# A change to a kernel

A Trainium2 kernel in Tile. Each change is traced through the code before it is run; then its result is given, and at the end why.

## The inputs

The reference program's inputs, by name, type and shape:

~~~text
x: float32 [16, 128, 512]
ctx_1024: float32 [16, 2048, 512]
L0_xattn_wq: float32 [512, 512]
L0_xattn_bq: float32 [512]
L0_xattn_wk: float32 [512, 512]
L0_xattn_bk: float32 [512]
L0_xattn_wv: float32 [512, 512]
L0_xattn_bv: float32 [512]
L0_xattn_wo: float32 [512, 512]
L0_xattn_bo: float32 [512]
L0_attn_in_proj_w: float32 [2048, 512]
L0_attn_conv_w: float32 [1024, 4]
L0_attn_conv_b: float32 [1024]
L0_attn_x_proj_w: float32 [64, 1024]
L0_attn_dt_proj_w: float32 [1024, 32]
L0_attn_dt_proj_b: float32 [1024]
L0_attn_A_log: float32 [1024, 16]
L0_attn_D: float32 [1024]
L0_attn_out_proj_w: float32 [512, 1024]
L0_attn_mlp_w1: float32 [2048, 512]
L0_attn_mlp_b1: float32 [2048]
L0_attn_mlp_w2: float32 [512, 2048]
L0_attn_mlp_b2: float32 [512]
L0_attn_norm1_w: float32 [512]
L0_ffn_cond: float32 [4, 2048, 256]
L0_ffn_mask: float32 [4, 2048]
L0_ffn_W_shared: float32 [512, 512]
L0_ffn_W_expert: float32 [512, 512]
L0_ffn_W_gate: float32 [512, 7]
L0_ffn_bias: float32 [512]
~~~

## The kernel

This version passes the check below. Parts that the changes do not touch are left out, as marked.

~~~python
from contextlib import ExitStack
import concourse.bass as bass
import concourse.tile as tile
from concourse import mybir
from concourse._compat import with_exitstack
from concourse.masks import make_identity
FP = mybir.dt.float32
AF = mybir.ActivationFunctionType
ALU = mybir.AluOpType
AX = mybir.AxisListType
PSUM = bass.MemoryType.PSUM
DRAM = bass.MemoryType.DRAM
P = 128
B, NQ, D, S = 16, 128, 512, 2048
H, HD = 16, 32
KC = D // P
SB = S // 512
DI, DS, DTR = 1024, 16, 32
EC = DI // P
DFF = 2048
FC = DFF // P
GB = 2
GT = GB * NQ
MB = 4
MT = MB * NQ
NE = 7
NH = 4
@with_exitstack
# ... lines 29 to 35 stand in the diff
    def const_in(name, shape):
        t = const.tile(shape, FP, tag=name, name=name)
        nc.gpsimd.dma_start(t, a[name])
        return t
    def row_in(pool, name):
        t = pool.tile([P, D], FP, tag=name, name=name)
        nc.gpsimd.dma_start(t, a[name].partition_broadcast(P))
        return t
    eps5 = const.tile([P, 1], FP, tag="eps5", name="eps5")
# ... lines 45 to 52 stand in the diff
    def moments(pool, dst, src):
        st = pool.tile([P, 6], FP, tag="st", name="st", bufs=4)
        nc.vector.bn_stats(st, src)
        nc.vector.bn_aggr(dst, st)
    def inv_sqrt(dst, src, eps):
        nc.scalar.activation(dst, src, AF.Sqrt, bias=eps)
        nc.vector.reciprocal(dst, dst)
    def mean_square(pool, dst, m):
# ... lines 61 to 145 stand in the diff
                        heads(ps)[:, oc, :],
                        wq[:, kc, oc * P : (oc + 1) * P],
                        xnT[:, kc, :],
                        start=(kc == 0),
                        stop=(kc == KC - 1),
                    )
            qT = pool.tile([P, KC, P], FP, tag="qT", name=f"qT{b}")
            for oc in range(KC):
                nc.scalar.activation(
                    qT[:, oc, :],
                    heads(ps)[:, oc, :],
                    AF.Identity,
                    bias=bq[:, oc : oc + 1],
# ... lines 159 to 535 stand in the diff
        ps_o = es.enter_context(tc.tile_pool(name="ps_o3", bufs=4, space=PSUM))
        ps_g = es.enter_context(tc.tile_pool(name="ps_g", bufs=1, space=PSUM))
        def fcon_in(name, shape):
            t = fcon.tile(shape, FP, tag=name, name=name)
            nc.gpsimd.dma_start(t, a[name])
            return t
        normw = row_in(fcon, "normw")
        b1 = fcon_in("b1", [P, FC])
        w2 = fcon_in("w2", [P, FC, D])
        b2 = row_in(fcon, "b2")
        wsh = fcon_in("wsh", [P, KC, D])
        wex = fcon_in("wex", [P, KC, D])
        wg = fcon_in("wg", [P, KC, NE])
        fbias = row_in(fcon, "fbias")
        ms = fcon.tile([P, B], FP, tag="ms", name="ms")
        mean_square(fcon, ms, mvz)
        inv_sqrt(rstd, ms, eps6)
        def hidden(m):
            zT = pool.tile([P, KC, MT], FP, tag="mT", name="mT", bufs=1)
            for i in range(MB):
                b = m * MB + i
                nc.vector.scalar_tensor_tensor(
                    xr[b], xr[b], rstd[:, b : b + 1], normw, ALU.mult, ALU.mult
                )
                ps = ps_w.tile([P, KC, P], FP, tag="ps", name="ps_mt")
                for kc in range(KC):
                    nc.tensor.transpose(ps[:, kc, :], xr[b][:, kc * P : (kc + 1) * P], ident)
                nc.vector.tensor_copy(zT[:, :, i * NQ : (i + 1) * NQ], ps)
            hs = []
            for fc in range(FC):
                ps = ps_w.tile([P, MT], FP, tag="ps", name="ps_h")
                for kc in range(KC):
                    nc.tensor.matmul(
                        ps,
                        w1[fc // 4][:, kc, (fc % 4) * P : (fc % 4 + 1) * P],
                        zT[:, kc, :],
# ... lines 572 to 574 left out
                t = pool.tile([P, MT], FP, tag="hs", name=f"hs{m}_{fc}", bufs=18)
                nc.scalar.activation(t, ps, AF.Gelu, bias=b1[:, fc : fc + 1])
                hs.append(t)
            return hs
        def second(m, hs):
            x1 = pool.tile([P, MB, D], FP, tag="x1", name="x1", bufs=1)
            nc.sync.dma_start(
                x1, x1d[m * MB : (m + 1) * MB].rearrange("b q d -> q b d")
            )
            mv2 = pool.tile([P, MB, 2], FP, tag="mv2", name="mv2")
            for i in range(MB):
                b = m * MB + i
                ps = ps_o.tile([P, D], FP, tag="o", name="ps_mlp")
                for fc in range(FC):
                    nc.tensor.matmul(
                        ps,
                        hs[fc][:, i * NQ : (i + 1) * NQ],
# ... lines 592 to 595 left out
                nc.gpsimd.tensor_tensor(xr[b], xr[b], b2, ALU.add)
                nc.vector.tensor_tensor(xr[b], xr[b], ps, ALU.add)
                moments(pool, mv2[:, i, :], xr[b])
            r2 = pool.tile([P, MB], FP, tag="r2", name="r2")
            mean_square(pool, r2, mv2)
            inv_sqrt(r2, r2, eps6)
            for i in range(MB):
                b = m * MB + i
                nc.vector.scalar_tensor_tensor(
                    xr[b], xr[b], r2[:, i : i + 1], normw, ALU.mult, ALU.mult
                )
                nc.vector.tensor_tensor(xr[b], xr[b], x1[:, i, :], ALU.add)
                moments(pool, mv2[:, i, :], xr[b])
            r3 = pool.tile([P, MB], FP, tag="r3", name="r3")
            inv_sqrt(r3, mv2[:, :, 1], eps5)
            return mv2, r3
        def experts(m, mv2, r3):
            pg = ps_g.tile([P, MB, NE], FP, tag="g", name="ps_g")
            fT = pool.tile([P, KC, MT], FP, tag="mT", name="fT", bufs=1)
            for i in range(MB):
                b = m * MB + i
                xf = pool.tile([P, D], FP, tag="xf", name="xf")
                nc.vector.tensor_scalar(
                    xf, xr[b], mv2[:, i, 0:1], r3[:, i : i + 1], ALU.subtract, ALU.mult
                )
                ps = ps_w.tile([P, KC, P], FP, tag="ps", name="ps_ft")
                for kc in range(KC):
                    nc.tensor.transpose(ps[:, kc, :], xf[:, kc * P : (kc + 1) * P], ident)
                nc.vector.tensor_copy(fT[:, :, i * NQ : (i + 1) * NQ], ps)
                for kc in range(KC):
                    nc.tensor.matmul(
                        pg[:, i, :],
                        fT[:, kc, i * NQ : (i + 1) * NQ],
# ... lines 629 to 633 left out
            nc.vector.tensor_reduce(gm, pg, AX.X, ALU.max)
            sc = pool.tile([P, MB, 8], FP, tag="sc", name="sc")
            nc.vector.memset(sc, 0.0)
            nc.vector.tensor_tensor(
                sc[:, :, 0:NE], pg, gm.to_broadcast([P, MB, NE]), ALU.subtract
            )
            nc.scalar.activation(sc[:, :, 0:NE], sc[:, :, 0:NE], AF.Exp)
            gs = pool.tile([P, MB, 1], FP, tag="gs", name="gs")
            nc.vector.tensor_reduce(gs, sc[:, :, 0:NE], AX.X, ALU.add)
            nc.vector.reciprocal(gs, gs)
            nc.vector.tensor_tensor(
                sc[:, :, 0:NE], sc[:, :, 0:NE], gs.to_broadcast([P, MB, NE]), ALU.mult
# ... lines 646 to 649 left out
            nc.vector.tensor_tensor(gs, top[:, :, 0:1], top[:, :, 1:2], ALU.add)
            nc.vector.reciprocal(gs, gs)
            nc.vector.tensor_tensor(
                top[:, :, 0:2], top[:, :, 0:2], gs.to_broadcast([P, MB, 2]), ALU.mult
            )
            nc.vector.tensor_tensor(gs, top[:, :, 0:1], top[:, :, 1:2], ALU.add)
            for i in range(MB):
                b = m * MB + i
                cols = slice(i * NQ, (i + 1) * NQ)
                pe = ps_o.tile([P, D], FP, tag="o", name="ps_e")
                psh = ps_o.tile([P, D], FP, tag="o", name="ps_sh")
                for ps, w in ((pe, wex), (psh, wsh)):
                    for kc in range(KC):
                        nc.tensor.matmul(
                            ps, fT[:, kc, cols], w[:, kc, :], start=(kc == 0), stop=(kc == KC - 1)
                        )
                r = pool.tile([P, D], FP, tag="res", name="res")
                nc.gpsimd.tensor_tensor(xr[b], xr[b], fbias, ALU.add)
                nc.vector.scalar_tensor_tensor(r, pe, gs[:, i, :], xr[b], ALU.mult, ALU.add)
                nc.vector.tensor_tensor(r, r, psh, ALU.add)
                nc.sync.dma_start(out[b], r)
        hs = hidden(0)
        for m in range(B // MB):
            norms = second(m, hs)
            if m + 1 < B // MB:
                hs = hidden(m + 1)
            experts(m, *norms)
def _layout(x, ctx_1024, **w):
    import numpy as np
    def rows(m):
        return m.reshape(-1, P, m.shape[1]).transpose(1, 0, 2)
    def chan(v):
        return v.reshape(-1, P).T
    def quarters(m):
        return np.stack([rows(m[:, i * 512 : (i + 1) * 512]) for i in range(4)])
    xa = {k[len("L0_xattn_") :]: v for k, v in w.items() if k.startswith("L0_xattn_")}
    sm = {k[len("L0_attn_") :]: v for k, v in w.items() if k.startswith("L0_attn_")}
# ... lines 687 to 732 left out
~~~

## The check

Each version is built for the chip and then run in the instruction-level simulator with its race detector on. The run must end, and the outputs must be finite and agree with the reference within bounds. A version can fail by a data race, a semaphore race, a deadlock, NaN or inf, wrong values, a read of memory that it has not written, or a refusal by the build. The simulator fills memory that was never written with NaN and refuses most reads of bytes that still belong to an earlier tile. Tile gives a tile its slot at its first write; tiles of one tag take their slots in the order in which the code first writes them, while other ready work may be reordered; a deadlock over slots is found when the kernel is built. The race detector takes semaphore waits and drains, with what follows from them, as order. Queue order serves between TensorE's matmuls and transposes, except in the row-tile case below; on another engine it does not order a compute instruction's write after an earlier compute instruction's read, whatever the distance. It also counts as data races, when nothing orders them, two engines on one PSUM bank and 32-partition quadrant, reads included; two matmuls from different row tiles of one tiling mode into one bank and quadrant; and two Pool instructions in which different Q7 cores both read or both write the same 16 partitions, the cores being counted from each operand's start partition. A wait on an engine's compute instruction covers its earlier compute instructions. Most reads of SBUF or PSUM bytes last written under another tensor's name are refused, padding included.

## Change 1, to the kernel above

~~~diff
--- before.py
+++ after.py
@@ -29,7 +29,6 @@
 def perceiver_layer(ctx: ExitStack, tc: tile.TileContext, a: dict, out: bass.AP):
     nc = tc.nc
     const = ctx.enter_context(tc.tile_pool(name="const", bufs=1))
-    wpool = ctx.enter_context(tc.tile_pool(name="wpool", bufs=4))
     dram = ctx.enter_context(tc.tile_pool(name="dram", bufs=1, space=DRAM))
     ident = const.tile([P, P], FP, tag="ident", name="ident")
     make_identity(nc, ident)
@@ -45,8 +44,9 @@
     nc.gpsimd.memset(eps5, 1e-5)
     eps6 = const.tile([P, 1], FP, tag="eps6", name="eps6")
     nc.gpsimd.memset(eps6, 1e-6)
-    xr = [const.tile([P, D], FP, tag=f"xr{b}", name=f"xr{b}") for b in range(B)]
     x1d = dram.tile([B, NQ, D], FP, tag="x1d", name="x1d")
+    zd = dram.tile([B, NQ, D], FP, tag="zd", name="zd")
+    bcd = dram.tile([B // GB, 2 * DS, GT], FP, tag="bcd", name="bcd")
     mv = const.tile([P, B, 2], FP, tag="mv", name="mv")
     rstd = const.tile([P, B], FP, tag="rstd", name="rstd")
     mvz = const.tile([P, B, 2], FP, tag="mvz", name="mvz")
@@ -61,85 +61,171 @@
         n = m.shape[1]
         nc.vector.tensor_tensor(dst, m[:, :, 0], m[:, :, 0], ALU.mult)
         nc.vector.tensor_tensor(dst, dst, m[:, :, 1], ALU.add)
-    def weights(name):
-        ts = []
-        for i in range(4):
-            t = wpool.tile([P, KC, 512], FP, tag="w8", name=f"{name}{i}")
-            nc.sync.dma_start(t, a[name][i])
-            ts.append(t)
-        return ts
+    def inv_sqrt_in_place(pool, dst, src, eps):
+        v = pool.tile([P, 1], FP, tag="rv", name="rv")
+        y = pool.tile([P, 1], FP, tag="ry", name="ry")
+        t = pool.tile([P, 1], FP, tag="rt", name="rt")
+        nc.vector.tensor_scalar_add(v, src, eps)
+        nc.scalar.activation(y, v, AF.Ln)
+        nc.scalar.activation(y, y, AF.Exp, scale=-0.5)
+        nc.vector.scalar_tensor_tensor(t, y, v, y, ALU.mult, ALU.mult)
+        nc.vector.tensor_scalar(t, t, -0.5, 1.5, ALU.mult, ALU.add)
+        nc.vector.tensor_tensor(dst, y, t, ALU.mult)
+    NG = B // GB
+    NU = B * SB * 4
+    LAG = 22
     with ExitStack() as es:
+        acon = es.enter_context(tc.tile_pool(name="acon", bufs=1))
         pool = es.enter_context(tc.tile_pool(name="att", bufs=2))
-        ps_s = es.enter_context(tc.tile_pool(name="ps_s", bufs=1, space=PSUM))
-        ps_w = es.enter_context(tc.tile_pool(name="ps_w", bufs=3, space=PSUM))
-        ps_a = es.enter_context(tc.tile_pool(name="ps_a", bufs=1, space=PSUM))
-        acon = es.enter_context(tc.tile_pool(name="acon", bufs=1))
+        ssm = es.enter_context(tc.tile_pool(name="ssm", bufs=2))
+        psum = es.enter_context(tc.tile_pool(name="psum", bufs=1, space=PSUM))
         es.enter_context(tc.manual_schedule())
-        bq = acon.tile([P, KC], FP, tag="bq", name="bq")
-        nc.gpsimd.dma_start(bq, a["bq"])
-        bk = acon.tile([P, KC], FP, tag="bk", name="bk")
-        nc.gpsimd.dma_start(bk, a["bk"])
-        bv = acon.tile([P, KC], FP, tag="bv", name="bv")
-        nc.gpsimd.dma_start(bv, a["bv"].rearrange("(c p) -> p c", p=P))
+        def acon_in(name, shape, src=None):
+            t = acon.tile(shape, FP, tag=name, name=name)
+            nc.gpsimd.dma_start(t, a[name] if src is None else src)
+            return t
+        banks = psum.tile([P, 4, 512], FP, tag="s", name="banks")
+        avp = psum.tile([P, 4, P], FP, tag="av", name="avp")
+        hst = psum.tile([P, NH, GT], FP, tag="h", name="hst")
+        kvp = psum.tile([P, 512], FP, tag="kv", name="kvp")
+        wk = acon.tile([P, KC, 512], FP, tag="wk", name="wk")
+        wv = acon.tile([P, KC, 512], FP, tag="wv", name="wv")
+        bq = acon_in("bq", [P, KC])
+        bk = acon_in("bk", [P, KC])
+        bv = acon_in("bv", [P, KC], a["bv"].rearrange("(c p) -> p c", p=P))
         bo = row_in(acon, "bo")
         scale = float(HD) ** -0.5
         nc.vector.tensor_scalar_mul(bq, bq, scale)
-        NU = B * SB * 4
+        ctx_t, kts, vts, qts, prs, pts, avs, stats, xts, wq_t, wo_t = ({} for _ in range(11))
+        def heads(ps):
+            return ps.rearrange("p (k q) -> p k q", q=P)
+        def load_ctx(g):
+            t = pool.tile([P, KC, 512], FP, tag="ctx", name=f"ctx{g}")
+            nc.sync.dma_start(t, a["ctxT"][g // SB, g % SB])
+            ctx_t[g] = t
+        def load_w(i, b):
+            t = pool.tile([P, KC, 512], FP, tag="wqo", name=f"wqo{i}_{b}", bufs=1)
+            nc.sync.dma_start(t, a["wqkvo"][i])
+            return t
+        def load_x(b):
+            t = pool.tile([P, D], FP, tag="x", name=f"x{b}", bufs=6)
+            nc.sync.dma_start(t, a["x"][b])
+            xts[b] = t
         def split(u):
             return u // 16, u // 4 % 4, u % 4
-        ctx_t, kts, vts, qts, pss, prs, pts, avp, avs, stats = ({} for _ in range(10))
-        def load_ctx(g):
-            t = pool.tile([P, KC, 512], FP, tag="ctx", name=f"ctx{g}", bufs=3)
-            nc.sync.dma_start(t, a["ctxT"][g // SB, g % SB])
-            ctx_t[g] = t
-        def ps_tile(name):
-            return ps_w.tile([P, 512], FP, tag="ps", name=name)
-        def heads(ps):
-            return ps.rearrange("p (k q) -> p k q", q=P)
         def k_mm(u):
-            ps = ps_tile("ps_k")
             hg = u % 4
             for kc in range(KC):
                 nc.tensor.matmul(
-                    ps,
+                    kvp,
                     wk[:, kc, hg * P : (hg + 1) * P],
                     ctx_t[u // 4][:, kc, :],
                     start=(kc == 0),
                     stop=(kc == KC - 1),
                 )
-            return ps
-        def k_out(u, ps):
+        def k_out(u):
             hg = u % 4
-            t = pool.tile([P, 512], FP, tag="kt", name=f"kt{u}", bufs=3)
-            nc.scalar.activation(t, ps, AF.Identity, bias=bk[:, hg : hg + 1])
+            t = pool.tile([P, 512], FP, tag="kt", name=f"kt{u}")
+            nc.vector.tensor_scalar(t, kvp, bk[:, hg : hg + 1], None, ALU.add)
             kts[u] = t
-        def v_mm(g, c):
-            ps = ps_tile("ps_v")
-            for kc in range(KC):
+        def v_mm(u):
+            hg = u % 4
+            for c in range(4):
+                for kc in range(KC):
+                    nc.tensor.matmul(
+                        kvp[:, c * P : (c + 1) * P],
+                        ctx_t[u // 4][:, kc, c * P : (c + 1) * P],
+                        wv[:, kc, hg * P : (hg + 1) * P],
+                        start=(kc == 0),
+                        stop=(kc == KC - 1),
+                    )
+        def v_out(u):
+            t = pool.tile([P, 512], FP, tag="v", name=f"v{u}", bufs=3)
+            nc.scalar.copy(t, kvp)
+            vts[u] = t
+        def scores(u):
+            b, sb, hg = split(u)
+            for j in range(4):
+                rows = slice(j * HD, (j + 1) * HD)
                 nc.tensor.matmul(
-                    ps,
-                    ctx_t[g][:, kc, c * P : (c + 1) * P],
-                    wv[:, kc, :],
-                    start=(kc == 0),
-                    stop=(kc == KC - 1),
-                )
-            return ps
-        def v_out(g, c, ps):
-            t = pool.tile([P, D], FP, tag="v", name=f"v{g}_{c}", bufs=9)
-            nc.vector.tensor_copy(t, ps)
-            vts[g, c] = t
-        def queries(b):
+                    banks[:, j, :], qts[b][rows, hg, :], kts[u][rows, :], start=True, stop=True
+                )
+            del kts[u]
+        def maxima(u):
+            b, sb, hg = split(u)
+            for j in (0, 2):
+                nc.vector.tensor_reduce(
+                    stats[b][0][:, sb, hg * 4 + j : hg * 4 + j + 2],
+                    banks[:, j : j + 2, :],
+                    AX.X,
+                    ALU.max,
+                    negate=True,
+                )
+        def exps(u):
+            b, sb, hg = split(u)
+            nm, sm = stats[b]
+            pr = pool.tile([P, 4, 512], FP, tag="pr", name=f"pr{u}", bufs=1)
+            for j in range(4):
+                h = hg * 4 + j
+                nc.scalar.activation(
+                    pr[:, j, :],
+                    banks[:, j, :],
+                    AF.Exp,
+                    bias=nm[:, sb, h : h + 1],
+                    accum_out=sm[:, sb, h : h + 1],
+                )
+            prs[u] = pr
+        def turn(u, i):
+            ps = heads(banks[:, i, :])
+            for j in range(4):
+                nc.tensor.transpose(ps[:, j, :], prs[u][:, j, i * P : (i + 1) * P], ident)
+            pT = pool.tile([P, 4, P], FP, tag="pT", name="pT", bufs=4)
+            if i % 2 == 0:
+                nc.vector.tensor_copy(pT, ps)
+            else:
+                nc.scalar.copy(pT, ps)
+            pts[u, i] = pT
+        def weighted(u):
+            b, sb, hg = split(u)
+            for i in range(4):
+                for j in range(4):
+                    nc.tensor.matmul(
+                        avp[j * HD : (j + 1) * HD, hg, :],
+                        vts[u][:, i * P + j * HD : i * P + (j + 1) * HD],
+                        pts[u, i][:, j, :],
+                        start=(i == 0),
+                        stop=(i == 3),
+                    )
+            for i in range(4):
+                del pts[u, i]
+            del vts[u], prs[u]
+            if hg == 3:
+                t = pool.tile([P, 4, P], FP, tag="avs", name=f"avs{b}_{sb}", bufs=5)
+                nc.scalar.copy(t, avp)
+                avs[b, sb] = t
+        def normal(b):
+            x = xts[b]
+            moments(pool, mv[:, b, :], x)
+            inv_sqrt_in_place(pool, rstd[:, b : b + 1], mv[:, b, 1:2], 1e-5)
             xn = pool.tile([P, D], FP, tag="xn", name="xn", bufs=1)
             nc.vector.tensor_scalar(
-                xn, xr[b], mv[:, b, 0:1], rstd[:, b : b + 1], ALU.subtract, ALU.mult
-            )
-            nc.gpsimd.tensor_tensor(xr[b], xr[b], bo, ALU.add)
-            ps = ps_tile("ps_xt")
+                xn, x, mv[:, b, 0:1], rstd[:, b : b + 1], ALU.subtract, ALU.mult
+            )
+            nc.gpsimd.tensor_tensor(x, x, bo, ALU.add)
+            xts[b, "n"] = xn
+            nm = pool.tile([P, SB, H], FP, tag="nm", name=f"nm{b}")
+            sm = pool.tile([P, SB, H], FP, tag="sm", name=f"sm{b}")
+            stats[b] = nm, sm
+        def turned(b, ps):
+            xn = xts.pop((b, "n"))
             for kc in range(KC):
                 nc.tensor.transpose(heads(ps)[:, kc, :], xn[:, kc * P : (kc + 1) * P], ident)
             xnT = pool.tile([P, KC, P], FP, tag="xnT", name="xnT", bufs=1)
             nc.vector.tensor_copy(xnT, heads(ps))
-            ps = ps_tile("ps_q")
+            xts[b, "t"] = xnT
+        def queries(b, ps):
+            xnT = xts.pop((b, "t"))
+            wq = wq_t.pop(b)
             for oc in range(KC):
                 for kc in range(KC):
                     nc.tensor.matmul(
@@ -159,377 +245,323 @@
                     scale=scale,
                 )
             qts[b] = qT
-            nm = pool.tile([P, SB, H], FP, tag="nm", name=f"nm{b}")
-            sm = pool.tile([P, SB, H], FP, tag="sm", name=f"sm{b}")
-            stats[b] = nm, sm
-        def scores(u):
-            b, sb, hg = split(u)
-            ps = ps_s.tile([P, 4, 512], FP, tag="s", name="ps_scores")
-            for j in range(4):
-                rows = slice(j * HD, (j + 1) * HD)
-                nc.tensor.matmul(
-                    ps[:, j, :], qts[b][rows, hg, :], kts[u][rows, :], start=True, stop=True
-                )
-            del kts[u]
-            pss[u] = ps
-        def maxima(u):
-            b, sb, hg = split(u)
-            nc.vector.tensor_reduce(
-                stats[b][0][:, sb, hg * 4 : (hg + 1) * 4], pss[u], AX.X, ALU.max, negate=True
-            )
-        def exps(u):
-            b, sb, hg = split(u)
+        def joined(b):
             nm, sm = stats[b]
-            pr = pool.tile([P, 4, 512], FP, tag="pr", name=f"pr{u}")
-            for j in range(4):
-                h = hg * 4 + j
-                nc.scalar.activation(
-                    pr[:, j, :],
-                    pss[u][:, j, :],
-                    AF.Exp,
-                    bias=nm[:, sb, h : h + 1],
-                    accum_out=sm[:, sb, h : h + 1],
-                )
-            prs[u] = pr
-            del pss[u]
-        def turn(u, i):
-            ps = ps_tile("ps_pt")
-            for j in range(4):
-                nc.tensor.transpose(
-                    heads(ps)[:, j, :], prs[u][:, j, i * P : (i + 1) * P], ident
-                )
-            pT = pool.tile([P, 4, P], FP, tag="pT", name="pT", bufs=8)
-            if i % 2 == 0:
-                nc.scalar.copy(pT, heads(ps))
-            else:
-                nc.vector.tensor_copy(pT, heads(ps))
-            pts[u, i] = pT
-        def weighted(u):
-            b, sb, hg = split(u)
-            if hg == 0:
-                avp[u // 4] = ps_a.tile([P, 4, P], FP, tag="av", name="av")
-            av = avp[u // 4]
-            for i in range(4):
-                for j in range(4):
-                    cols = slice(hg * P + j * HD, hg * P + (j + 1) * HD)
-                    nc.tensor.matmul(
-                        av[j * HD : (j + 1) * HD, hg, :],
-                        vts[u // 4, i][:, cols],
-                        pts[u, i][:, j, :],
-                        start=(i == 0),
-                        stop=(i == 3),
-                    )
-            for i in range(4):
-                del pts[u, i]
-            if hg == 3:
-                t = pool.tile([P, 4, P], FP, tag="avs", name=f"avs{b}_{sb}", bufs=6)
-                nc.scalar.copy(t, av)
-                avs[b, sb] = t
-        def joined(b):
-            nm, sm = stats.pop(b)
             lo = pool.tile([P, 1, H], FP, tag="lo", name="lo")
-            nc.vector.tensor_reduce(
-                lo.rearrange("p a h -> p (a h)"), nm.rearrange("p s h -> p h s"), AX.X, ALU.min
-            )
+            flat = lo.rearrange("p a h -> p (a h)")
+            nc.vector.tensor_reduce(flat, nm.rearrange("p s h -> p h s"), AX.X, ALU.min)
             nc.vector.tensor_tensor(nm, lo.to_broadcast([P, SB, H]), nm, ALU.subtract)
             nc.scalar.activation(nm, nm, AF.Exp)
             nc.vector.tensor_tensor(sm, sm, nm, ALU.mult)
-            nc.vector.tensor_reduce(
-                lo.rearrange("p a h -> p (a h)"), sm.rearrange("p s h -> p h s"), AX.X, ALU.add
-            )
+            nc.vector.tensor_reduce(flat, sm.rearrange("p s h -> p h s"), AX.X, ALU.add)
             nc.vector.reciprocal(lo, lo)
             nc.vector.tensor_tensor(nm, nm, lo.to_broadcast([P, SB, H]), ALU.mult)
-            fx = pool.tile([P, SB * H, HD], FP, tag="fx", name="fx", bufs=1)
-            nc.gpsimd.tensor_copy(
-                fx, nm.rearrange("p s h -> p (s h)").unsqueeze(2).to_broadcast([P, SB * H, HD])
-            )
-            return fx.rearrange("p h d -> p (h d)")
-        def factors(fx, sb):
-            ps = ps_tile("ps_f")
+        fxs = {}
+        def spread_out(b, sb):
+            fx = pool.tile([P, H, HD], FP, tag="fx", name="fx")
+            nc.gpsimd.tensor_copy(fx, stats[b][0][:, sb, :].unsqueeze(2).to_broadcast([P, H, HD]))
+            fxs[b, sb] = fx.rearrange("p h d -> p (h d)")
+        def scaled(b, sb, ps):
+            fx = fxs.pop((b, sb))
             for hg in range(4):
-                k = sb * 4 + hg
-                nc.tensor.transpose(heads(ps)[:, hg, :], fx[:, k * P : (k + 1) * P], ident)
-            return ps
-        def scaled(b, sb, ps, aT):
+                nc.tensor.transpose(heads(ps)[:, hg, :], fx[:, hg * P : (hg + 1) * P], ident)
             t = avs.pop((b, sb))
             if sb == 0:
+                aT = pool.tile([P, KC, P], FP, tag="aT", name="aT", bufs=1)
+                avs[b] = aT
                 nc.vector.tensor_tensor(aT, t, heads(ps), ALU.mult)
             else:
                 nc.vector.tensor_tensor(t, t, heads(ps), ALU.mult)
-                nc.gpsimd.tensor_tensor(aT, aT, t, ALU.add)
-        def attended(b, aT):
-            ps = ps_tile("ps_o")
+                nc.gpsimd.tensor_tensor(avs[b], avs[b], t, ALU.add)
+        def attended(b, ps):
+            aT, wo, x = avs.pop(b), wo_t.pop(b), xts[b]
             for kc in range(KC):
                 nc.tensor.matmul(
                     ps, aT[:, kc, :], wo[:, kc, :], start=(kc == 0), stop=(kc == KC - 1)
                 )
-            nc.vector.tensor_tensor(xr[b], xr[b], ps, ALU.add)
-            nc.sync.dma_start(x1d[b], xr[b])
-            moments(pool, mv[:, b, :], xr[b])
-        nc.sync.dma_start(xr[0], a["x"][0])
-        ws = []
-        for i in range(4):
-            ws.append(wpool.tile([P, KC, 512], FP, tag="w8", name=f"wqkvo{i}"))
-        wq, wk, wv, wo = ws
+            nc.vector.tensor_tensor(x, x, ps, ALU.add)
+            nc.sync.dma_start(x1d[b], x)
+            moments(pool, mv[:, b, :], x)
+            inv_sqrt_in_place(pool, rstd[:, b : b + 1], mv[:, b, 1:2], 1e-5)
+        xproj = acon_in("xproj", [P, EC, DTR + 2 * DS])
+        dtproj = acon_in("dtproj", [DTR, DI])
+        convw = acon_in("convw", [P, EC, 4])
+        convb = acon_in("convb", [P, EC])
+        dtb = acon_in("dtb", [P, EC])
+        dskip = acon_in("dskip", [P, EC])
+        aneg = acon_in("alog", [P, EC, DS])
+        zTs, xas, zss, xds, bcs, dts, wts, ysum, ys, wts_in = ({} for _ in range(10))
+        def bt(t):
+            return t.rearrange("p (b t) -> p b t", b=GB)
+        def load_win(g, i):
+            t = ssm.tile([P, KC, P], FP, tag="ws", name=f"win{g}_{i}", bufs=4)
+            nc.sync.dma_start(t, a["win"][i // 4][:, :, (i % 4) * P : (i % 4 + 1) * P])
+            wts_in[g, i] = t
+        def load_wout(g, i, ec):
+            t = ssm.tile([P, KC, P], FP, tag="ws", name=f"wout{g}_{i}_{ec}", bufs=4)
+            nc.sync.dma_start(t.rearrange("p a b -> p (a b)"), a["wout"][:, ec, :])
+            wts_in[g, i, ec] = t.rearrange("p a b -> p (a b)")
+        def normed(b):
+            x = xts[b]
+            nc.vector.tensor_scalar(
+                x, x, mv[:, b, 0:1], rstd[:, b : b + 1], ALU.subtract, ALU.mult
+            )
+        def z_turned(b, ps):
+            g, i = divmod(b, GB)
+            if i == 0:
+                zTs[g] = ssm.tile([P, KC, GT], FP, tag="zT", name=f"zT{g}", bufs=1)
+            for kc in range(KC):
+                nc.tensor.transpose(heads(ps)[:, kc, :], xts[b][:, kc * P : (kc + 1) * P], ident)
+            nc.scalar.copy(zTs[g][:, :, i * NQ : (i + 1) * NQ], heads(ps))
+        def in_proj(g, i, ps):
+            w = wts_in.pop((g, i))
+            for kc in range(KC):
+                nc.tensor.matmul(
+                    ps, w[:, kc, :], zTs[g][:, kc, :], start=(kc == 0), stop=(kc == KC - 1)
+                )
+        def x_part(g, ec, ps):
+            ps = ps[:, 0:GT]
+            in_proj(g, ec, ps)
+            t = ssm.tile([P, GT], FP, tag="xa", name=f"xa{g}_{ec}", bufs=10)
+            nc.scalar.activation(
+                t, ps, AF.Identity, bias=convb[:, ec : ec + 1], scale=convw[:, ec, 3:4]
+            )
+            for k in (2, 1, 0):
+                s = 3 - k
+                nc.vector.scalar_tensor_tensor(
+                    bt(t)[:, :, s:],
+                    bt(ps)[:, :, 0 : NQ - s],
+                    convw[:, ec, k : k + 1],
+                    bt(t)[:, :, s:],
+                    ALU.mult,
+                    ALU.add,
+                )
+            xas[g, ec] = t
+        def z_part(g, ec, ps):
+            ps = ps[:, 0:GT]
+            in_proj(g, EC + ec, ps)
+            t = ssm.tile([P, GT], FP, tag="zs", name=f"zs{g}_{ec}", bufs=16)
+            nc.scalar.copy(t, ps)
+            zss[g, ec] = t
+        def silus(g, ts):
+            for ec in range(EC):
+                nc.scalar.activation(ts[g, ec], ts[g, ec], AF.Silu)
+            nc.scalar.preload_act_table_set("natural_log_exp_and_others")
+        def x_proj(g, ps):
+            ps = ps[0 : DTR + 2 * DS, 0:GT]
+            for ec in range(EC):
+                nc.tensor.matmul(
+                    ps, xproj[:, ec, :], xas[g, ec], start=(ec == 0), stop=(ec == EC - 1)
+                )
+            xd = ssm.tile([DTR + 2 * DS, GT], FP, tag="xd", name=f"xd{g}")
+            nc.vector.tensor_copy(xd, ps)
+            nc.sync.dma_start(bcd[g], xd[DTR:, :])
+            xds[g] = xd
+        def load_bc(g, q):
+            for base in (0, DS):
+                t = ssm.tile([P, NH, GT], FP, tag="bc", name=f"bc{g}_{q}_{base}", bufs=8)
+                rows = bcd[g, base + q * NH : base + (q + 1) * NH, :]
+                nc.sync.dma_start(
+                    t.rearrange("p n t -> p (n t)"),
+                    rows.rearrange("n t -> (n t)").partition_broadcast(P),
+                )
+                bcs[g, q, base > 0] = t
+        def dt_first(g, ec, ps):
+            ps = ps[:, 0:GT]
+            nc.tensor.matmul(
+                ps, dtproj[:, ec * P : (ec + 1) * P], xds[g][0:DTR, :], start=True, stop=True
+            )
+            e = ssm.tile([P, GT], FP, tag="e", name="e", bufs=1)
+            nc.scalar.activation(e, ps, AF.Abs, bias=dtb[:, ec : ec + 1])
+            nc.scalar.activation(e, e, AF.Exp, scale=-1.0)
+            dt = ssm.tile([P, GT], FP, tag="dt", name="dt")
+            nc.vector.tensor_scalar(dt, ps, dtb[:, ec : ec + 1], 0.0, ALU.add, ALU.max)
+            u = ssm.tile([P, GT], FP, tag="u", name="u", bufs=1)
+            nc.gpsimd.tensor_scalar(u, e, 1.0, 1.0, ALU.mult, ALU.add)
+            dts[g, ec] = dt, e, u
+        def dt_second(g, ec):
+            dt, e, u = dts[g, ec]
+            nc.vector.scalar_tensor_tensor(e, u, 1.0, e, ALU.subtract, ALU.subtract)
+            nc.scalar.activation(u, u, AF.Ln)
+            nc.gpsimd.tensor_tensor(dt, dt, e, ALU.subtract)
+            nc.gpsimd.tensor_tensor(dt, dt, u, ALU.add)
+            dx = ssm.tile([P, GT], FP, tag="dx", name="dx")
+            nc.gpsimd.tensor_tensor(dx, dt, xas[g, ec], ALU.mult)
+            dts[g, ec] = dt, dx
+        def inputs(g, r):
+            ec, q = divmod(r, 4)
+            w = ssm.tile([P, NH, GT], FP, tag="w", name="w", bufs=3)
+            dx = dts[g, ec][1]
+            nc.gpsimd.tensor_tensor(
+                w, dx.unsqueeze(1).to_broadcast([P, NH, GT]), bcs[g, q, False], ALU.mult
+            )
+            wts[g, r] = w
+        def decays(g, r):
+            ec, q = divmod(r, 4)
+            dt = dts[g, ec][0]
+            nc.vector.memset(hst.rearrange("p n (b t) -> p (n b) t", b=GB)[:, :, 0:1], 0.0)
+            for i in range(NH):
+                n = q * NH + i
+                nc.scalar.activation(
+                    bt(hst[:, i, :])[:, :, 1:], bt(dt)[:, :, 1:], AF.Exp, scale=aneg[:, ec, n : n + 1]
+                )
+            if q == 0:
+                y = ssm.tile([P, GT], FP, tag="y", name="y")
+                nc.scalar.activation(y, xas[g, ec], AF.Copy, scale=dskip[:, ec : ec + 1])
+                ys[g, ec] = y
+        def scan(g, r):
+            ec, q = divmod(r, 4)
+            w = wts.pop((g, r))
+            flat = hst.rearrange("p n t -> p (n t)")
+            nc.vector.tensor_tensor_scan(
+                flat, flat, w.rearrange("p n t -> p (n t)"), 0.0, ALU.mult, ALU.add
+            )
+            nc.vector.tensor_tensor(w, hst, bcs[g, q, True], ALU.mult)
+            if q == 0:
+                s = ssm.tile([P, 2, GT], FP, tag="ysum", name="ysum", bufs=1)
+                nc.gpsimd.tensor_tensor(s, w[:, 0:2, :], w[:, 2:4, :], ALU.add)
+                ysum[g, ec] = s
+            else:
+                s = ysum[g, ec]
+                nc.gpsimd.tensor_tensor(s, s, w[:, 0:2, :], ALU.add)
+                nc.gpsimd.tensor_tensor(s, s, w[:, 2:4, :], ALU.add)
+            if q == 3:
+                y = ys.pop((g, ec))
+                nc.gpsimd.tensor_tensor(y, y, s[:, 0, :], ALU.add)
+                nc.gpsimd.tensor_tensor(y, y, s[:, 1, :], ALU.add)
+                nc.gpsimd.tensor_tensor(zss[g, ec], y, zss[g, ec], ALU.mult)
+                del ysum[g, ec], xas[g, ec], dts[g, ec]
+        def projected(g, i, ps):
+            b = g * GB + i
+            x = xts.pop(b)
+            for ec in range(EC):
+                nc.tensor.matmul(
+                    ps,
+                    zss[g, ec][:, i * NQ : (i + 1) * NQ],
+                    wts_in.pop((g, i, ec)),
+                    start=(ec == 0),
+                    stop=(ec == EC - 1),
+                )
+                if ec + 4 < EC:
+                    load_wout(g, i, ec + 4)
+            nc.vector.tensor_tensor(x, x, ps, ALU.add)
+            moments(pool, mvz[:, b, :], x)
+            nc.sync.dma_start(zd[b], x)
+        early, late, loads = ({} for _ in range(3))
+        def put(where, u, f):
+            where.setdefault(u, []).append(f)
+        for b in range(B):
+            s = 16 * b
+            if b:
+                put(loads, s - 11, lambda b=b: load_x(b))
+                put(loads, s - 8, lambda b=b: wq_t.update({b: load_w(0, b)}))
+                put(early, s - 6, lambda b=b: normal(b))
+                put(late, s - 5, lambda ps, b=b: turned(b, ps))
+                put(late, s - 4, lambda ps, b=b: queries(b, ps))
+            e = s + 16
+            put(loads, e - 2, lambda b=b: wo_t.update({b: load_w(3, b)}))
+            put(early, e + 1, lambda b=b: joined(b))
+            for sb in range(SB):
+                put(early, e + 1 + sb, lambda b=b, sb=sb: spread_out(b, sb))
+                put(late, e + 2 + sb, lambda ps, b=b, sb=sb: scaled(b, sb, ps))
+            put(late, e + 6, lambda ps, b=b: attended(b, ps))
+            put(early, e + 7, lambda b=b: normed(b))
+            put(late, e + 8, lambda ps, b=b: z_turned(b, ps))
+        for g in range(NG):
+            p = 32 * (g + 1)
+            for ec in range(EC):
+                put(loads, p + 7 + ec, lambda g=g, ec=ec: load_win(g, ec))
+                put(loads, p + 7 + ec, lambda g=g, ec=ec: load_win(g, EC + ec))
+                put(late, p + 9 + ec, lambda ps, g=g, ec=ec: x_part(g, ec, ps))
+                put(late, p + 9 + ec, lambda ps, g=g, ec=ec: z_part(g, ec, ps))
+            put(early, p + 17, lambda g=g: silus(g, xas))
+            put(late, p + 18, lambda ps, g=g: x_proj(g, ps))
+            for q in range(4):
+                put(loads, p + 19 + q, lambda g=g, q=q: load_bc(g, q))
+            put(early, p + 19, lambda g=g: silus(g, zss))
+            s = p + LAG
+            for ec in range(EC):
+                put(late, s - 3 + 4 * ec, lambda ps, g=g, ec=ec: dt_first(g, ec, ps))
+                put(early, s - 2 + 4 * ec, lambda g=g, ec=ec: dt_second(g, ec))
+            for i in range(GB):
+                for ec in range(4):
+                    put(loads, s + 32 + 2 * i, lambda g=g, i=i, ec=ec: load_wout(g, i, ec))
+                put(late, s + 33 + 2 * i, lambda ps, g=g, i=i: projected(g, i, ps))
+        load_x(0)
         nc.sync.dma_start(wk, a["wqkvo"][1])
         load_ctx(0)
         nc.sync.dma_start(wv, a["wqkvo"][2])
-        nc.sync.dma_start(wq, a["wqkvo"][0])
-        load_ctx(1)
-        nc.sync.dma_start(wo, a["wqkvo"][3])
-        for b in range(1, B):
-            nc.sync.dma_start(xr[b], a["x"][b])
-        k_out(0, k_mm(0))
-        for c in range(4):
-            v_out(0, c, v_mm(0, c))
-        moments(pool, mv[:, 0, :], xr[0])
-        inv_sqrt(rstd[:, 0:1], mv[:, 0:1, 1], eps5)
-        bvx = pool.tile([P, KC, P], FP, tag="fx", name="bvx", bufs=1)
+        wo = load_w(3, -1)
+        nc.scalar.preload_act_table_set("natural_log_exp_and_others")
+        nc.scalar.activation(aneg, aneg, AF.Exp)
+        nc.vector.tensor_scalar_mul(aneg, aneg, -1.0)
+        bvx = pool.tile([P, KC, P], FP, tag="fx", name="bvx")
         nc.vector.tensor_copy(bvx, bv.unsqueeze(2).to_broadcast([P, KC, P]))
-        ps = ps_tile("ps_b")
+        k_mm(0)
+        k_out(0)
+        v_mm(0)
+        v_out(0)
+        ps = banks[:, 0, :]
         for kc in range(KC):
             nc.tensor.matmul(ps, bvx[:, kc, :], wo[:, kc, :], start=(kc == 0), stop=(kc == KC - 1))
         nc.vector.tensor_tensor(bo, bo, ps, ALU.add)
-        queries(0)
-        for b in range(1, B):
-            moments(pool, mv[:, b, :], xr[b])
-        inv_sqrt(rstd[:, 1:], mv[:, 1:, 1], eps5)
-        joint = None
-        for u in range(NU + 7):
-            at = u % 16
-            live, prev = u < NU, 1 <= u <= NU
-            if live and u % 4 == 0 and u // 4 + 2 < B * SB:
+        wq_t[0] = load_w(0, 0)
+        load_ctx(1)
+        normal(0)
+        turned(0, banks[:, 1, :])
+        queries(0, banks[:, 2, :])
+        last = 32 * NG + LAG + 32 + 4
+        for u in range(last):
+            live = u < NU
+            for f in loads.get(u, ()):
+                f()
+            if u % 4 == 3 and u // 4 + 2 < B * SB:
                 load_ctx(u // 4 + 2)
             if live:
                 scores(u)
-            if 2 <= u < NU + 2:
-                weighted(u - 2)
+            if 1 <= u <= NU:
+                weighted(u - 1)
             if live:
                 maxima(u)
-            if prev:
-                turn(u - 1, 0)
-                turn(u - 1, 1)
             if u + 1 < NU:
-                ps = k_mm(u + 1)
+                k_mm(u + 1)
+            for f in early.get(u, ()):
+                f()
             if live:
                 exps(u)
             if u + 1 < NU:
-                k_out(u + 1, ps)
-            if prev:
-                turn(u - 1, 2)
-                turn(u - 1, 3)
-            if live and u // 4 + 1 < B * SB:
-                v_out(u // 4 + 1, u % 4, v_mm(u // 4 + 1, u % 4))
-            done = u // 16 - 1
-            if done >= 0:
-                if at == 1:
-                    joint = joined(done)
-                    aT = pool.tile([P, KC, P], FP, tag="aT", name="aT", bufs=1)
-                elif at in (2, 3, 4, 5):
-                    scaled(done, at - 2, factors(joint, at - 2), aT)
-                elif at == 6:
-                    attended(done, aT)
-            if at == 12 and u // 16 + 1 < B:
-                queries(u // 16 + 1)
-    win = weights("win")
+                k_out(u + 1)
+            if live:
+                for i in range(4):
+                    turn(u, i)
+            g, r = divmod(u - 32 - LAG, 32)
+            scans = 0 <= g < NG
+            if scans:
+                decays(g, r)
+            for i, f in enumerate(late.get(u, ())):
+                f(banks[:, i % 4, :])
+            if u + 1 < NU:
+                v_mm(u + 1)
+            if scans:
+                scan(g, r)
+            g, r = divmod(u + 1 - 32 - LAG, 32)
+            if 0 <= g < NG:
+                inputs(g, r)
+            if u + 1 < NU:
+                v_out(u + 1)
     with ExitStack() as es:
-        pool = es.enter_context(tc.tile_pool(name="ssm", bufs=2))
-        mcon = es.enter_context(tc.tile_pool(name="mcon", bufs=1))
-        ps_w = es.enter_context(tc.tile_pool(name="ps_w2", bufs=3, space=PSUM))
-        ps_h = es.enter_context(tc.tile_pool(name="ps_h", bufs=2, space=PSUM))
-        ps_y = es.enter_context(tc.tile_pool(name="ps_y", bufs=1, space=PSUM))
-        def mcon_in(name, shape):
-            t = mcon.tile(shape, FP, tag=name, name=name)
-            nc.gpsimd.dma_start(t, a[name])
-            return t
-        xproj = mcon_in("xproj", [P, EC, DTR + 2 * DS])
-        dtproj = mcon_in("dtproj", [DTR, DI])
-        convw = mcon_in("convw", [P, EC, 4])
-        convb = mcon_in("convb", [P, EC])
-        dtb = mcon_in("dtb", [P, EC])
-        dskip = mcon_in("dskip", [P, EC])
-        aneg = mcon_in("alog", [P, EC, DS])
-        wout = mcon_in("wout", [P, EC, D])
-        nc.scalar.activation(aneg, aneg, AF.Exp)
-        nc.vector.tensor_scalar_mul(aneg, aneg, -1.0)
-        sel = mcon.tile([DTR + 2 * DS, 2 * DS, P], FP, tag="sel", name="sel")
-        nc.vector.tensor_copy(
-            sel,
-            ident[0 : DTR + 2 * DS, DTR : DTR + 2 * DS]
-            .unsqueeze(2)
-            .to_broadcast([DTR + 2 * DS, 2 * DS, P]),
-        )
-        inv_sqrt(rstd, mv[:, :, 1], eps5)
-        def bt(t):
-            return t.rearrange("p (b t) -> p b t", b=GB)
-        def project(g):
-            zT = pool.tile([P, KC, GT], FP, tag="zT", name="zT", bufs=1)
-            xa, zs = [], []
-            xd = pool.tile([DTR + 2 * DS, GT], FP, tag="xd", name="xd")
-            def normed(i):
-                b = g * GB + i
-                nc.vector.tensor_scalar(
-                    xr[b], xr[b], mv[:, b, 0:1], rstd[:, b : b + 1], ALU.subtract, ALU.mult
-                )
-                ps = ps_w.tile([P, KC, P], FP, tag="ps", name="ps_zt")
-                for kc in range(KC):
-                    nc.tensor.transpose(ps[:, kc, :], xr[b][:, kc * P : (kc + 1) * P], ident)
-                nc.scalar.copy(zT[:, :, i * NQ : (i + 1) * NQ], ps)
-            def in_proj(ec):
-                ps = ps_w.tile([P, GT], FP, tag="ps", name="ps_in")
-                for kc in range(KC):
-                    nc.tensor.matmul(
-                        ps,
-                        win[ec // 4][:, kc, (ec % 4) * P : (ec % 4 + 1) * P],
-                        zT[:, kc, :],
-                        start=(kc == 0),
-                        stop=(kc == KC - 1),
-                    )
-                return ps
-            def x_part(ec):
-                ps = in_proj(ec)
-                xp = pool.tile([P, GB, NQ + 3], FP, tag="xp", name="xp")
-                nc.gpsimd.memset(xp[:, :, 0:3], 0.0)
-                nc.scalar.copy(xp[:, :, 3:], bt(ps))
-                t = pool.tile([P, GT], FP, tag="xa", name=f"xa{g}_{ec}", bufs=16)
-                nc.vector.tensor_scalar(
-                    bt(t), xp[:, :, 0:NQ], convw[:, ec, 0:1], convb[:, ec : ec + 1], ALU.mult, ALU.add
-                )
-                for k in range(1, 4):
-                    nc.vector.scalar_tensor_tensor(
-                        bt(t), xp[:, :, k : k + NQ], convw[:, ec, k : k + 1], bt(t), ALU.mult, ALU.add
-                    )
-                xa.append(t)
-            def z_part(ec):
-                t = pool.tile([P, GT], FP, tag="zs", name=f"zs{g}_{ec}", bufs=16)
-                nc.scalar.copy(t, in_proj(EC + ec))
-                zs.append(t)
-            def silus():
-                for t in xa + zs:
-                    nc.scalar.activation(t, t, AF.Silu)
-                nc.scalar.preload_act_table_set("natural_log_exp_and_others")
-                ps = ps_w.tile([DTR + 2 * DS, GT], FP, tag="ps", name="ps_xp")
-                for ec in range(EC):
-                    nc.tensor.matmul(
-                        ps, xproj[:, ec, :], xa[ec], start=(ec == 0), stop=(ec == EC - 1)
-                    )
-                nc.vector.tensor_copy(xd, ps)
-            units = [lambda i=i: normed(i) for i in range(GB)]
-            units += [lambda ec=ec: x_part(ec) for ec in range(EC)]
-            units += [lambda ec=ec: z_part(ec) for ec in range(EC)]
-            units += [silus]
-            return units, xa, zs, xd
-        def spread(g, xd, q):
-            both = []
-            for base in (0, DS):
-                t = pool.tile([P, NH, GT], FP, tag="bc", name=f"bc{g}_{q}_{base}", bufs=8)
-                for i in range(0, NH, 2):
-                    ps = ps_w.tile([P, 2, GT], FP, tag="ps", name="ps_bc")
-                    for k in range(2):
-                        nc.tensor.matmul(
-                            ps[:, k, :],
-                            sel[:, base + q * NH + i + k, :],
-                            xd,
-                            start=True,
-                            stop=True,
-                        )
-                    nc.scalar.copy(t[:, i : i + 2, :], ps)
-                both.append(t)
-            return both
-        def steps(xd, xa, ec):
-            ps = ps_w.tile([P, GT], FP, tag="ps", name="ps_dt")
-            nc.tensor.matmul(
-                ps, dtproj[:, ec * P : (ec + 1) * P], xd[0:DTR, :], start=True, stop=True
-            )
-            e = pool.tile([P, GT], FP, tag="e", name="e")
-            nc.scalar.activation(e, ps, AF.Abs, bias=dtb[:, ec : ec + 1])
-            nc.scalar.activation(e, e, AF.Exp, scale=-1.0)
-            dt = pool.tile([P, GT], FP, tag="dt", name="dt")
-            nc.vector.tensor_scalar(dt, ps, dtb[:, ec : ec + 1], 0.0, ALU.add, ALU.max)
-            u = pool.tile([P, GT], FP, tag="u", name="u")
-            nc.vector.tensor_scalar_add(u, e, 1.0)
-            nc.vector.scalar_tensor_tensor(e, u, 1.0, e, ALU.subtract, ALU.subtract)
-            nc.gpsimd.tensor_tensor(dt, dt, e, ALU.subtract)
-            nc.scalar.activation(u, u, AF.Ln)
-            nc.gpsimd.tensor_tensor(dt, dt, u, ALU.add)
-            dx = pool.tile([P, GT], FP, tag="dx", name="dx")
-            nc.gpsimd.tensor_tensor(dx, dt, xa[ec], ALU.mult)
-            return dt, dx
-        def scan(dt, dx, xa, zs, bc, ec, after):
-            py = ps_y.tile([P, GT], FP, tag="y", name="ps_y")
-            for q in range(DS // NH):
-                h = ps_h.tile([P, NH, GT], FP, tag="h", name="ps_h")
-                flat = h.rearrange("p n t -> p (n t)")
-                nc.vector.memset(
-                    h.rearrange("p n (b t) -> p (n b) t", b=GB)[:, :, 0:1], 0.0
-                )
-                for i in range(NH):
-                    n = q * NH + i
-                    nc.scalar.activation(
-                        bt(h[:, i, :])[:, :, 1:], bt(dt)[:, :, 1:], AF.Exp, scale=aneg[:, ec, n : n + 1]
-                    )
-                w = pool.tile([P, NH, GT], FP, tag="w", name="w", bufs=4)
-                nc.gpsimd.tensor_tensor(
-                    w, dx.unsqueeze(1).to_broadcast([P, NH, GT]), bc[q][0], ALU.mult
-                )
-                wf = w.rearrange("p n t -> p (n t)")
-                nc.vector.tensor_tensor_scan(flat, flat, wf, 0.0, ALU.mult, ALU.add)
-                nc.vector.tensor_tensor(w, h, bc[q][1], ALU.mult)
-                for i in range(NH):
-                    n = q * NH + i
-                    nc.tensor.matmul(
-                        py, ident, w[:, i, :], start=(n == 0), stop=(n == DS - 1)
-                    )
-                after(q)
-            t = pool.tile([P, GT], FP, tag="yt", name="yt")
-            nc.vector.scalar_tensor_tensor(
-                t, xa[ec], dskip[:, ec : ec + 1], py, ALU.mult, ALU.add
-            )
-            nc.vector.tensor_tensor(zs[ec], t, zs[ec], ALU.mult)
-        def projected(g, zs, i):
-            b = g * GB + i
-            ps = ps_w.tile([P, D], FP, tag="ps", name="ps_out")
-            for ec in range(EC):
-                nc.tensor.matmul(
-                    ps,
-                    zs[ec][:, i * NQ : (i + 1) * NQ],
-                    wout[:, ec, :],
-                    start=(ec == 0),
-                    stop=(ec == EC - 1),
-                )
-            nc.vector.tensor_tensor(xr[b], xr[b], ps, ALU.add)
-            moments(pool, mvz[:, b, :], xr[b])
-        NG = B // GB
-        left = []
-        es.enter_context(tc.manual_schedule(engines={mybir.EngineType.Activation}))
-        units, xa, zs, xd = project(0)
-        for unit in units:
-            unit()
-        bc = [spread(0, xd, q) for q in range(DS // NH)]
-        cur = steps(xd, xa, 0)
-        for g in range(NG):
-            units, nxa, nzs, nxd = project(g + 1) if g + 1 < NG else ([], None, None, None)
-            units = left + units
-            nbc = []
-            for ec in range(EC):
-                n = -(-len(units) // (EC - 1))
-                for unit in units[ec * n : (ec + 1) * n]:
-                    unit()
-                if ec + 1 < EC:
-                    nxt = steps(xd, xa, ec + 1)
-                elif g + 1 < NG:
-                    nxt = steps(nxd, nxa, 0)
-                def after(q):
-                    if ec == EC - 1 and g + 1 < NG:
-                        nbc.append(spread(g + 1, nxd, q))
-                scan(*cur, xa, zs, bc, ec, after)
-                cur = nxt
-            left = [lambda g=g, zs=zs, i=i: projected(g, zs, i) for i in range(GB)]
-            xa, zs, xd, bc = nxa, nzs, nxd, nbc
-        for unit in left:
-            unit()
-    w1 = weights("w1")
-    with ExitStack() as es:
+        wpool = es.enter_context(tc.tile_pool(name="wpool", bufs=4))
+        w1 = []
+        for i in range(4):
+            t = wpool.tile([P, KC, 512], FP, tag="w8", name=f"w1{i}")
+            nc.sync.dma_start(t, a["w1"][i])
+            w1.append(t)
+        xpool = es.enter_context(tc.tile_pool(name="xpool", bufs=1))
+        xr = []
+        for b in range(B):
+            t = xpool.tile([P, D], FP, tag=f"xr{b}", name=f"xr{b}")
+            nc.sync.dma_start(t, zd[b])
+            xr.append(t)
         pool = es.enter_context(tc.tile_pool(name="ffn", bufs=2))
         fcon = es.enter_context(tc.tile_pool(name="fcon", bufs=1))
         ps_w = es.enter_context(tc.tile_pool(name="ps_w3", bufs=3, space=PSUM))
~~~

### Trace

1. Inventory, in diff order.
 - Top: `wpool` and the 16 resident `xr` tiles go; DRAM tiles `zd` and `bcd` come.
 - Helpers: `weights` goes; `inv_sqrt_in_place` comes (tags `rv`, `ry`, `rt`).
 - Attention: PSUM becomes four fixed tiles `banks`, `avp`, `hst`, `kvp`; tag `x` gets `bufs=6`, `wqo` and `pr` one slot each, `pT` four, `avs` five, `ctx` two.
 - The SSM phase moves into the same loop, in pool `ssm`, with tables `loads`, `early`, `late` keyed by `u`, and `LAG = 22`. Everything is under `tc.manual_schedule()` with no engine list.
 - FFN: `w1` and `xr` are reloaded, `xr` from `zd`.

2. PSUM sum: `banks` 4x512 fp32 is 4 banks, `avp` 1, `hst` 4x256 fp32 is 4 KiB or 2 banks, `kvp` 1. Total 8 of 8, so it fits.

3. SBUF in bytes, small tiles padded to 32.
 - const: 512+32+32+128+64+128 = 896.
 - acon: 16384 (`wk`,`wv`) + 96 + 2048 + 2048 + 4096 + 128 + 96 + 512 = 25408.
 - att: ctx 16384, wqo 8192, x 12288, kt 4096, v 6144, pr 8192, pT 8192, avs 10240, xn and xnT 4096, qT 4096, nm/sm 1024, st/rv/ry/rt/lo 448, fx 4096, aT 2048 = 89536.
 - ssm: ws 8192, zT 4096, xa 10240, zs 16384, xd 2048, bc 32768, e 1024, dt 2048, u 1024, dx 2048, w 12288, y 2048, ysum 2048 = 96256.
 - Total 212096. The Trainium skill's SBUF page leaves about 208 KiB. It fits by about 700 bytes, which leaves no room for another 2 KiB slot.

4. Do the attention tags turn over in order?
 - `ctx` g is loaded at u = 4g-5; its slot's old tile g-2 is last read by `k_mm(4g-5)` and `v_mm(4g-5)` in iteration 4g-6.
 - `pT` of u-1 is read by `weighted(u - 1)` before `turn(u, i)`; `pr` of u-1 was read in u-1.
 - `kt` u+1 replaces u-1, already scored; `v` u+1 replaces u-2, consumed in iteration u-1.
 - `avs` (b+1,1) comes at s+24, while (b,0) is freed at s+18.
 - `wqo`: wq at s-8, read at s-4; wo at s+14, read at s+22; the next wq, for b+1, is loaded at s+8 and read at s+12. These alternate cleanly.

5. `ws`, four slots. At u = p+9, `load_win(g, 2)` needs the slots of `win{g}_0`, whose reader `x_part(g, 0)` is in `late` of the same iteration, after the load in the code. Is that a cycle? The reader needs tiles loaded at p+7, earlier on the queue, and `zT` from older work. Nothing it needs lies behind the stalled DMA, so the sync queue only waits and then moves on.

6. `x`, six slots, each tile living from `load_x(b)` to `projected`.
 - Loads: x0 before the loop, then `put(loads, s - 11, ...)` with s = 16b: x1 at 5, x2 at 21, x3 at 37, x4 at 53, x5 at 69, x6 at 85.
 - Release of x0: for g = 0, p = 32 and s = 32+22 = 54. `projected(0, 0)` is at `s + 33 + 2 * i` = 87; it does `x = xts.pop(b)`, adds `ps` into x, takes moments and sends `zd[b]`. So x0 is still to be written and read at 87.
 - At u = 85 six tiles x0..x5 are alive and x6 must take x0's slot. Its DMA on `nc.sync` has to wait for the accesses of iteration 87.

7. Is this a harmless stall, as in step 5? `projected(0, 0)` multiplies by `wts_in.pop((g, i, ec))`. Those tiles come from `put(loads, s + 32 + 2 * i, ... load_wout(...))`, that is u = 86, and `load_wout` issues on `nc.sync`. In code order the x6 load (85) stands before the `wout0_0_*` loads (86) on that queue. So x6 waits for `projected(0, 0)`, `projected(0, 0)` waits for the `wout` tiles, and these stand behind x6. That is a cycle.

8. Could anything break the cycle?
 - Another queue: both loaders write `nc.sync.dma_start`, so no.
 - Reordering: `tc.manual_schedule()` covers this whole block. The removed SSM code passed `engines={mybir.EngineType.Activation}` to restrict it; the form without a list reads as holding every engine to code order, the sync queue included. If SP were free to reorder, the wout loads could go first; no printed line gives that freedom.
 - Early wout: `load_wout` for ec 0..3 appears only at u = 86, and ec 4..7 only inside `projected`.
 - Count: x7 is loaded at 101 and x1 freed at 89, so only the even tiles collide. The same pattern recurs at 32g+85 against 32g+87, but g = 0 already stops.

9. Remaining places.
 - `xa`, ten slots: (g+1,7) is written at p+48 over (g,5), freed at p+42.
 - `zs`, sixteen: group g+2 starts at p+73, group g ends at p+57.
 - `zT`: next write at p+24, last read at p+16.
 - `e` and `u`: `dt_first(ec)` at s-3+4ec follows `dt_second(ec-1)` at s-6+4ec.
 - `fx`: sb 2 is spread at e+3, sb 0 was read at e+2.
 - `kvp`: four value groups run one after another in one bank, so a later `first_mm` clears only bits of finished groups.
 - `tensor_tensor(w, hst, ...)` has one PSUM input, and the Pool operations take SBUF only.

10. Forecast: space, PSUM and most rings close, but the sixth-slot ring of `x` asks for a seventh tile at u = 85, two iterations before x0 is given up, and the weights that would free it are queued behind the request. The cycle does not depend on timing and should surface while the kernel is built, before any simulated race or value. A deadlock is expected.

Verdict before the run: it deadlocks (chance of passing: 8 in 100).

### Result

The version deadlocked.

~~~text
DeadlockException: Deadlock detected!
Tile x6_8085 (needed by I-8086, InstDMACopy from kernel.py::112) is waiting for a slot of tag 'x' of pool 'att' (bufs=6); all of that tag's slots are held by x0_118, x1_571, x2_1871, x3_3202, x4_4735, x5_6314.
If the tiles on a line above must be live at the same time, raise bufs= for their tag or give some of them another tag.
  line 761, in kernel: with tile.TileContext(nc) as tc:
~~~

## Trying a fix

Steps 6 and 7 found this: `x6_8085` waits in tag `x` while `x0_118` to `x5_6314` hold its six slots. The repair must place each load after `projected` has queued its `wout` tiles and released x, yet before `normal`; `s - 8` gives 88, between 87 and 90.

~~~diff
--- before.py
+++ after.py
@@ -454,5 +454,5 @@
             s = 16 * b
             if b:
-                put(loads, s - 11, lambda b=b: load_x(b))
+                put(loads, s - 8, lambda b=b: load_x(b))
                 put(loads, s - 8, lambda b=b: wq_t.update({b: load_w(0, b)}))
                 put(early, s - 6, lambda b=b: normal(b))
~~~

The x6 load now follows the `wout` loads of 86, `projected(0, 0)` and its `zd` store at 87, and precedes `normal(6)` at 90. Each later even tile keeps this spacing; odd ones have more room. The slot count and the SBUF total stay unchanged. The other rings recount cleanly, including `ws`, `bc` and `avs`. What remains is the risk of a race, a build refusal or a wrong value that the deadlock hid. Chance of passing: 77 in 100.

The patched version passed the check.

The run confirms that issuing each x load of the loop three iterations later lets the build and the simulated check pass; the patched version was not run on a chip. The patch cures the fault for the check, as the load now follows the release. It gives up lead: `load_x(b)` comes two iterations before `normal(b)` instead of five, also for x1 to x5, whose slots are fresh, and for odd tiles, which had room already. So the "must" of the try is too strict for "each load": only the even tiles from x6 on needed a later load.

## Why change 1 failed

The deciding rule, from the message, is that a tile's first write needs a free slot of its tag. With the order of one queue kept, a load that waits for a slot also holds back what stands behind it there, so the release must need nothing from behind it. The iteration numbers come from the code. Before the change no slot of these tiles was reused: the sixteen `xr` tiles each had a tag of their own in `const`.

On a chip. The build stops while the instructions are being ordered, so no program exists and nothing reaches a chip.

The trace in hindsight. The forecast was right, and steps 6 and 7 decided it. The message confirms the tag, the tile and the six holders, but does not print what blocks the release of x0; that part comes from the code.

Step 7 leaves out a shorter loop: x0's own `nc.sync.dma_start(zd[b], x)` also stands behind the x6 load, so loading `wout` earlier would not by itself free the slot.

Step 8 rests partly on a reading of `tc.manual_schedule()` without a list as fixing the order of every engine; the deadlock agrees with it. The pass of the patched version settles for the check the fit of step 3 and the rings of steps 4, 5 and 9.

To carry over. When resident tiles become a ring of slots in a software-pipelined schedule, compute for each load the iteration of the last access to the tile whose slot it takes. Then check whether anything that access needs, its own store included, is issued behind the waiting load on the same queue.
